# A change to a kernel

A Trainium2 kernel in raw Bass. Each change is traced through the code before it is run; then its result is given, and at the end why.

## The inputs

From the reference program:

~~~python
kernel_name = 'mk_decoder_preln_d2_seqx_r8_7fca3c'
~~~

The reference program's inputs, by name, type and shape:

~~~text
x: float32 [4, 256, 128]
ctx_1024: float32 [4, 256, 128]
mask_BxS2_ik0: int32 [4, 256]
L0_attn_wq: float32 [128, 128]
L0_attn_wk: float32 [128, 128]
L0_attn_wv: float32 [128, 128]
L0_xattn_Wq: float32 [128, 128]
L0_xattn_Wk: float32 [128, 128]
L0_xattn_Wv: float32 [128, 128]
L0_xattn_Wo: float32 [128, 128]
L0_xattn_W_bias: float32 [256, 256]
L0_ffn_w_gate: float32 [8, 128]
L0_ffn_w_in: float32 [8, 512, 128]
L0_ffn_w_out: float32 [8, 128, 512]
L1_attn_Wq: float32 [128, 128]
L1_attn_bq: float32 [128]
L1_attn_Wk: float32 [128, 128]
L1_attn_bk: float32 [128]
L1_attn_Wv: float32 [128, 128]
L1_attn_bv: float32 [128]
L1_attn_Wo: float32 [128, 128]
L1_attn_bo: float32 [128]
L1_xattn_WQ: float32 [128, 128]
L1_xattn_WK: float32 [128, 128]
L1_xattn_WV: float32 [128, 128]
L1_xattn_WO: float32 [128, 128]
L1_ffn_Wg: float32 [4, 128, 4]
L1_ffn_bg: float32 [4, 4]
L1_ffn_W1: float32 [4, 128, 512]
L1_ffn_b1: float32 [4, 512]
L1_ffn_W2: float32 [4, 512, 128]
L1_ffn_b2: float32 [4, 128]
~~~

## The kernel

This version passes the check below. Parts that the changes do not touch are left out, as marked.

~~~python
import concourse.bass as bass
from concourse import mybir
from contextlib import ExitStack
B, T, D = 4, 256, 128
H, DH = 16, 8
P = 128
NT = B * T // P
TPB = T // P
HALF = B * T // 2
HPG = 4
G = H // HPG
QUAD = P // HPG
MAXROW = 3 * DH
# ... lines 14 to 19 stand in the diff
        self.engine, self.semaphore, self.base, self.n = engine, semaphore, 0, 0
    def mark(self, instruction):
        instruction.then_inc(self.semaphore, 1)
        self.n += 1
    def wait(self):
        self.engine.wait_ge(self.semaphore, self.base + self.n)
    def step(self, instruction):
        self.mark(instruction)
        self.wait()
# ... lines 29 to 34 left out
def decoder_kernel(nc, w, out):
    f32, f32r, bf16 = mybir.dt.float32, mybir.dt.float32r, mybir.dt.bfloat16
    ALU, ACT, AX = mybir.AluOpType, mybir.ActivationFunctionType, mybir.AxisListType
    ds = bass.ds
    ctx = ExitStack()
    with ctx:
        def sb(name, shape, dt=f32):
            return ctx.enter_context(nc.sbuf_tensor(name, shape, dt))
# ... lines 43 to 45 left out
        ident = sb("ident", [P, P])
        identb = sb("identb", [P, P], bf16)
        trib = sb("trib", [P, TPB + 1, P], bf16)
        one_row = sb("one_row", [P, 1])
# ... lines 50 to 67 left out
        selr = sb("selr", [P, 2, G, 2, P], f32r)
# ... lines 69 to 71 left out
        k1hi = sb("k1hi", [P, B * T], f32r)
        k1lo = sb("k1lo", [P, B * T], f32r)
# ... lines 74 to 83 left out
        expbT = sb_early("expbT", [P, TPB, T])
        ek = sb_early("ek", [P, TPB, B, D])
# ... lines 86 to 101 left out
        bigr = sb("bigr", [P, 8192], f32r)
        ps = ctx.enter_context(nc.psum_tensor("ps", [P, 8, 512], f32))
# ... lines 104 to 107 left out
                xn[:, :, :].rearrange("p (a t) d -> p a (t d)", a=2))
        rot2 = tuple(big[:, n:n + 1024].rearrange("p (a n) -> p a n", a=2) for n in (1024, 7168))
# ... lines 110 to 118 stand in the diff
        oT = big[:, 6144:7168].rearrange("p (g t) -> p g t", g=G)
# ... lines 120 to 159 left out
        S = {}
        def s(name):
            if name not in S:
                S[name] = sem(name)
            return S[name]
# ... lines 165 to 167 left out
        block = ctx.enter_context(nc.Block())
# ... lines 169 to 199 stand in the diff
                sp.dma_start(dst, src).then_inc(s("ld_" + name), 16)
# ... lines 201 to 222 left out
            load("ff1", b1[:, :, :], w["b1"])
            load("ff1", b2[:, :], w["b2"])
            load("ff1", tie1[:, :, :], w["tie1"].partition_broadcast(P))
# ... lines 226 to 251 stand in the diff
                sp.wait_ge(s("final"), hf + 1)
                sp.dma_start(rows[:, n, :], x[:, n, :]).then_inc(s("stored"), 16)
            sp.wait_ge(s("stored"), 32)
        @block.gpsimd
        def _(pool):
            own = OwnOrder(pool, s("pool_own"))
            pool.sem_inc(s("ff1_pad"), 2)
            pool.memset(halfs[:, :], -0.5).then_inc(s("const"), 1)
# ... lines 260 to 269 stand in the diff
                own.step(pool.tensor_scalar(vare[:, n], mv[:, n, 1], LN_EPS, None, ALU.add))
                pool.tensor_tensor(rstd[:, n], vare[:, n], halfs[:, n], ALU.pow).then_inc(s("ln_rstd"), 1)
            def attention_values(L, vals):
                with pool.Fori(0, B) as b:
                    for g in range(G):
                        pool.wait_ge(s(L + "_pv"), G * b + g + 1)
                        pool.tensor_copy(vaug[:, :, HPG * g:HPG * g + HPG, 0:DH],
                                         vals[:, ds(TPB * b, TPB), HPG * DH * g:HPG * DH * (g + 1)]
                                         .rearrange("p k (h d) -> p k h d", d=DH)).then_inc(s(L + "_vaug"), 1)
            for hf in range(2):
                rstds("at0", hf)
            for n, a in enumerate((1, 0)):
                pool.wait_ge(s("at0_rot"), 4 + 2 * (n + 1))
                pool.tensor_tensor(rot1[1][:, a, :], rot1[1][:, a, :], rot2[1][:, a, :], ALU.add).then_inc(s("at0_sum1"), 1)
            pool.wait_ge(s("ctx_mx"), 1)
            for k in range(TPB):
                pool.tensor_tensor(ek[:, k, :, :], ek[:, k, :, :],
                                   ctx_max[:, 2, k:k + 1, :].broadcast_to([P, B, D]), ALU.subtract).then_inc(s("ctx_kd"), 1)
            pool.wait_ge(s("ld_xa0"), 32)
            pool.tensor_tensor(expbT[:, :, :], wbiasT[:, :, :], wbiasT[:, :, :], ALU.subtract).then_inc(s("ctx_kd"), 1)
# ... lines 290 to 327 left out
            def values(b):
                i = b % 2
                pool.wait_ge(s("at1_qe"), TPB * (b + 1))
                if b >= 2:
                    pool.wait_ge(s("at1_kv"), b - 1)
                for t in range(TPB):
                    for a in range(2):
                        last = pool.tensor_scalar(rv[:, i, t, a * D:a * D + D], qkv[:, i, t, 2 * D:3 * D],
                                                  sincos[:, t, a:a + 1], None, ALU.mult)
                last.then_inc(s("at1_rv"), 1)
# ... lines 338 to 352 left out
            def round_(r):
                for u in range(2 * E1):
# ... lines 355 to 358 left out
                    pool.tensor_tensor(cur[:, c], cur[:, c], yw[:, u % 2, :], ALU.add).then_inc(s("ff1_pad"), 1)
            with pool.Fori(0, R1) as r:
                round_(r)
# ... lines 362 to 369 stand in the diff
            act.sem_inc(s("ff1_ctev"), 1)
            act.sem_inc(s("ff1_cwb"), 1)
# ... lines 372 to 374 left out
            def evacuate_xnT(L, hf, bank=None):
                act.wait_ge(s("ln_xT"), ln(L, 2) + hf + 1)
                act.activation(xnT[:, hf * HALF:hf * HALF + HALF], ps[:, bank or 6 + hf, :], ACT.Copy
                               ).then_inc(s("ln_xnT"), 1)
            def context(tiles):
                for n in tiles:
                    b, jt = n // TPB, n % TPB
                    act.wait_ge(s("ctx_pe"), n + 1)
# ... lines 383 to 397 stand in the diff
                    act.activation(qhi[:, a, hf * HALF:hf * HALF + HALF], rot1[hf][:, a, :], ACT.Copy
                                   ).then_inc(s("at0_hi"), 1)
            context(range(NT // 2))
            for hf in range(2):
                evacuate_xnT("at0", hf)
            for hf in range(2):
                act.wait_ge(s("at0_v"), hf + 1)
# ... lines 405 to 419 stand in the diff
                act.activation(weights[:, c], ps[:, 2 * hf, :], ACT.Copy).then_inc(s("xa0_dne"), 1)
# ... lines 421 to 459 stand in the diff
                evacuate_xnT("xa0", hf)
                act.wait_ge(s("xa0_q"), hf + 1)
                act.activation(gate_q[:, hf * HALF:hf * HALF + HALF], ps[:, 4 + hf, :], ACT.Tanh, scale=0.5
                               ).then_inc(s("xa0_th"), 1)
            for k in range(2):
                act.wait_ge(s("we_pe"), 4 * (k + 1))
                act.activation(we0[:, 4 * k:4 * k + 4, :], ps[:, 4 + k, :].rearrange("p (e d) -> p e d", d=D),
                               ACT.Copy).then_inc(s("we_ev"), 1)
            for hf in range(2):
                evacuate_xnT("ff0", hf)
            for hf in range(2):
                act.wait_ge(s("ctx_k1"), hf + 1)
                act.activation(k1hi[:, hf * HALF:hf * HALF + HALF], ps[:, 6 + hf, :], ACT.Copy).then_inc(s("ctx_hi"), 1)
# ... lines 473 to 484 left out
            for n in range(NT):
# ... lines 486 to 488 left out
                for e in range(E0 // 2):
                    last = act.activation(prod[:, n % 2, e, :], ps[:, 2 * (n % 2), e * D:e * D + D], ACT.Copy,
                                          scale=cw[:, n * E0 + e:n * E0 + e + 1])
# ... lines 492 to 495 left out
            def exponentials(b):
                act.wait_ge(s("at1_sub"), b + 1)
                act.activation(qkv[:, b % 2, :, 0:2 * D], qkv[:, b % 2, :, 0:2 * D], ACT.Exp).then_inc(s("at1_ex"), 1)
            def queries(b):
# ... lines 500 to 503 left out
                act.activation(qT[:, b % 2, 1, :], ps[:, 6, 0:T], ACT.Copy, scale=-1.0, bias=1.0).then_inc(s("at1_qTe"), 1)
# ... lines 505 to 511 left out
            for b in range(B):
                if b + 2 < B:
                    exponentials(b + 2)
# ... lines 515 to 525 stand in the diff
                act.activation(cwb[:, u % 8, :], ps[:, 6, :], ACT.Copy).then_inc(s("ff1_cwb"), 1)
            def gelus(U, u):
                for c in range(FC):
# ... lines 529 to 531 left out
                    act.activation(gel[:, c, :], ps[:, c, :], ACT.Gelu_apprx_tanh,
                                   bias=b1[:, u % E1, c:c + 1]).then_inc(s("ff1_gel"), 1)
# ... lines 534 to 536 left out
            def gate_rows(Hf, hf, bank=7):
                act.wait_ge(s("ff1_ct"), Hf + 1)
                act.activation(cwT[:, hf, :], ps[0:2 * E1, bank, :], ACT.Copy).then_inc(s("ff1_ctev"), 1)
# ... lines 540 to 562 left out
        def _(dve):
# ... lines 564 to 566 left out
                dve.sem_inc(s(L + "_red"), 2)
                dve.sem_inc(s(L + "_mrg"), 1)
                dve.sem_inc(s(L + "_on"), 1)
                dve.sem_inc(s(L + "_res"), TPB)
# ... lines 571 to 603 left out
            def rotated_rest(n, a):
                dve.wait_ge(s("at0_hi"), n + 1)
                v.tensor_tensor(qlo[:, a, 0:HALF], rot1[0][:, a, :], qhi[:, a, 0:HALF].bitcast(f32), ALU.subtract
                                ).then_inc(s("at0_lo"), 1)
# ... lines 608 to 615 left out
            dve.wait_ge(s("ctx_ev"), NT)
# ... lines 617 to 620 left out
            def reciprocal_weights(hf):
                c = slice(hf * HALF, hf * HALF + HALF)
# ... lines 623 to 652 stand in the diff
                        dve.wait_ge(s(L + "_rs"), TPB * b + t + 1)
                        on = v.tensor_tensor(oN[:, t, :].rearrange("p (h d) -> p h d", d=DH), o[:, :, 0:DH],
                                             rs[:, t, :].unsqueeze(2).broadcast_to([P, H, DH]), ALU.mult)
                        if causal:
# ... lines 657 to 661 left out
                            v.scalar_tensor_tensor(oN[:, t, :], odif[:, t, :], maskf[:, ds(TPB * b + t, 1)],
                                                   oN[:, t, :], ALU.mult, ALU.add).then_inc(s(L + "_on"), 1)
                        else:
                            on.then_inc(s(L + "_on"), 1)
# ... lines 666 to 679 stand in the diff
            ln_normalise("xa0", 1)
            for hf in range(2):
                c = slice(hf * HALF, hf * HALF + HALF)
# ... lines 683 to 686 left out
            for hf in range(2):
                dve.wait_ge(s("xa0_o"), hf + 1)
                xb = x[:, 4 * hf:4 * hf + 4, :]
# ... lines 690 to 782 left out
            def outputs(b):
                for t in range(TPB):
                    dve.wait_ge(s("at1_out"), TPB * b + t + 1)
                    if b >= 1 and t == 0:
                        dve.wait_ge(s("at1_aT"), b)
                    own.step(v.tensor_scalar(part[:, :, :], ps[:, 2:4, 0:D + H], sincos[:, t, 0:1], None, ALU.mult))
                    v.scalar_tensor_tensor(comb[:, :, :], ps[:, 2:4, D + H:2 * (D + H)], sincos[:, t, 1:2],
                                           part[:, :, :], ALU.mult, ALU.add).then_inc(s("at1_comb"), 1)
                    dve.wait_ge(s("at1_comb"), TPB * b + t + 1)
                    z = comb[:, :, D:D + H]
                    own.step(v.tensor_scalar(z, z, Z_EPS, None, ALU.max))
                    own.step(v.reciprocal(z, z))
                    own.step(v.tensor_tensor(att2[:, :, :].rearrange("p a (h d) -> p a h d", d=DH),
                                             comb[:, :, 0:D].rearrange("p a (h d) -> p a h d", d=DH),
                                             z.unsqueeze(3).broadcast_to([P, 2, H, DH]), ALU.mult))
                    v.tensor_tensor(att[:, t, :], att2[:, 0, :], att2[:, 1, :], ALU.add).then_inc(s("at1_att"), 1)
# ... lines 799 to 809 left out
            for hf in range(2):
                dve.wait_ge(s("at1_wo"), hf + 1)
                xb = x[:, 4 * hf:4 * hf + 4, :]
# ... lines 813 to 820 left out
            own.wait()
            for hf in range(2):
                c = slice(hf * HALF, hf * HALF + HALF)
                dve.wait_ge(s("xa1_hi"), hf + 1)
                v.tensor_tensor(qlo[:, 0, c], ps[:, hf, :], qhi[:, 0, c].bitcast(f32), ALU.subtract
                                ).then_inc(s("xa1_lo"), 1)
# ... lines 827 to 831 left out
            def gate_a(Hf, r, bank=7):
                dve.wait_ge(s("ff1_lg"), Hf + 1)
                gates_before(ps[:, bank, 0:4 * E1].rearrange("p (n e) -> p n e", e=E1),
                             bg1[:, ds(r, 1), :].broadcast_to([P, 4, E1]), tie1[:, :, :], 4, E1
                             ).then_inc(s("ff1_dif"), 1)
            def first_gates():
# ... lines 838 to 844 stand in the diff
                own.step(v.scalar_tensor_tensor(cw[:, 0:m], dif[:, 0:m], 1.0, selh[:, 0:m], ALU.add, ALU.mult))
                own.step(v.tensor_copy(cwr[:, 0:m], cw[:, 0:m]))
# ... lines 847 to 865 left out
            def add_experts(hf):
                dve.wait_ge(s("fin_T"), hf + 1)
                xb = x[:, 4 * hf:4 * hf + 4, :]
# ... lines 869 to 895 left out
            dve.wait_ge(s("ln_xnT"), ln("ff1", 2) + 2)
# ... lines 897 to 903 left out
        @block.tensor
# ... lines 905 to 911 stand in the diff
                    n = 4 * hf + i
                    pe.wait_ge(s("ln_xn"), ln(L, NT) + n + 1)
                    last = pe.transpose(ps[:, bank or 6 + hf, i * P:i * P + P], xn[:, n, :], ident[:, :])
                last.then_inc(s("ln_xT"), 1)
            def context(tiles):
                for n in tiles:
                    if n >= 2:
                        pe.wait_ge(s("ctx_ev"), n - 1)
                    pe.matmul(ps[:, 4 + n % 2, 0:3 * D], ctxT[:, n * P:n * P + P], wctx[:, 0:3, :], start=True, stop=True
                              ).then_inc(s("ctx_pe"), 1)
            def rotary_projections(hf):
                c = slice(hf * HALF, hf * HALF + HALF)
                for n, k in enumerate((2, 3, 0, 1)):
                    if hf:
                        pe.wait_ge(s("at0_rot"), n + 1)
# ... lines 927 to 933 left out
            pe.wait_ge(s("ln_xnT"), ln("at0", 2) + 1)
            rotary_projections(0)
            for hf in range(2):
                pe.wait_ge(s("ln_xnT"), ln("at0", 2) + hf + 1)
                for n in range(4):
                    tile = 4 * hf + n
# ... lines 940 to 1058 stand in the diff
                for a, src in enumerate((ek, ekv)):
                    for bl in range(2):
                        for t in range(TPB):
# ... lines 1062 to 1073 stand in the diff
                transpose_xn("xa0", hf)
                pe.wait_ge(s("ln_xnT"), ln("xa0", 2) + hf + 1)
# ... lines 1076 to 1096 left out
                last = pe.matmul(ps[:, 4, n * E0:n * E0 + E0], xnT[:, n * P:n * P + P], wgate0[:, :], start=True, stop=True)
            last.then_inc(s("ff0_lg"), 1)
# ... lines 1099 to 1105 stand in the diff
                                     start=(k == 0), stop=(k == TPB - 1))
            last.then_inc(s("ctx_vm"), 1)
# ... lines 1108 to 1127 left out
            def keys_values(b):
# ... lines 1129 to 1141 left out
                for a in range(2):
                    for t in range(TPB):
                        keys = (qkv[:, i, t, D:2 * D], kc[:, i, t, :])[a]
# ... lines 1145 to 1172 left out
            pe.wait_ge(s("at1_aTe"), B)
            for hf in range(2):
                for n in range(4):
# ... lines 1176 to 1190 stand in the diff
                for n in range(4):
# ... lines 1192 to 1200 left out
            def first_logits():
# ... lines 1202 to 1210 stand in the diff
                hf, e = u // E1, u % E1
                c = slice(hf * HALF, hf * HALF + HALF)
# ... lines 1213 to 1277 left out
def shape_constants():
# ... lines 1279 to 1302 left out
    head = np.arange(D) // DH
# ... lines 1304 to 1352 left out
~~~

## The check

Each version is built for the chip and then run in the instruction-level simulator with its race detector on. The run must end, and the outputs must be finite and agree with the reference within bounds. A version can fail by a data race, a semaphore race, a deadlock, NaN or inf, wrong values, a read of memory that it has not written, or a refusal by the build. The simulator fills memory that was never written with NaN and refuses most reads of bytes that still belong to an earlier tile.

## Change 1, to the kernel above

~~~diff
--- before.py
+++ after.py
@@ -14,6 +14,7 @@
 E0, F0 = 8, 512
 E1, F1, R1 = 4, 512, 4
 FC = F1 // P
+FIRST_BANKS = (6, 7, 4, 5)
 LN_EPS, Z_EPS = 1e-5, 1e-6
 class OwnOrder:
     def __init__(self, engine, semaphore):
@@ -110,9 +111,7 @@
         ctx_max = big[:, 6144:6912].rearrange("p (m k d) -> p m k d", m=3, k=TPB)
         qhi = bigr[:, 0:2048].rearrange("p (a n) -> p a n", a=2)
         qlo = bigr[:, 2048:4096].rearrange("p (a n) -> p a n", a=2)
-        qs = sb("qs", [P, G, T], f32r)
-        ks = sb("ks", [P, G, T], f32r)
-        km = bigr[:, 4096:8192].rearrange("p (h t) -> p h t", h=H)
+        qk = sb("qk", [P, G, 2, T], f32r)
         vaug = sb("vaug", [P, TPB, H, QUAD])
         nmax = sb("nmax", [P, TPB, G, P])
         prob = big[:, 0:4096].rearrange("p (s n) -> p s n", s=8)
@@ -169,31 +168,26 @@
         def wait(engine, semaphore, value):
             if not isinstance(value, int) or value > 0:
                 engine.wait_ge(semaphore, value)
-        def there(b):
-            return not isinstance(b, int) or b >= 0
-        AFT_STEP = H + 2
+        AFT_SLOT = 2
+        STACK_SLOTS = {13: (1, 0), 15: (1, 1), 3: (0, 2), 9: (0, 3)}
+        STACKED_SLOTS = {14: (1, 0), 0: (0, 1), 4: (0, 2), 10: (0, 3)}
         def place(t):
             return TPB - 1 - t
-        def pipelined(engine, step, before_first=None, before_loop=None, beside={}):
-            def batch(b, first, follow):
+        def stacked(table, k, b):
+            ahead, g = table.get(k, (0, 0))
+            if k in table and 1 <= b + ahead < B:
+                return b + ahead, g
+            return None
+        def pipelined(slot, beside={}):
+            for b in range(B + 1):
                 for k in range(H):
-                    if not first:
-                        step(H + k, b - 1, follow)
-                    step(k, b, follow)
-            for k in range(H // 2 - 1, H):
-                step(k, -1, True)
-            if before_first:
-                before_first()
-            batch(0, True, True)
-            if before_loop:
-                before_loop()
-            with engine.Fori(1, B - 1) as b:
-                batch(b, False, True)
-            batch(B - 1, False, False)
-            for k in range(H, 2 * H):
-                step(k, B - 1, None)
-                if k in beside:
-                    beside[k]()
+                    slot(k, b)
+                    if b == B and k in beside:
+                        beside[k]()
+        def lagging(k, b, lag):
+            h = k - lag
+            b, h = (b, h) if h >= 0 else (b - 1, h + H)
+            return (b, h) if 0 <= b < B else None
         @block.sync
         def _(sp):
             def load(name, dst, src):
@@ -226,26 +220,9 @@
             load("ff1", sel_e[:, :, :], w["sel_e"])
             load("ff0", wi0[:, :, :, :], w["wi0"])
             load("ff0", wo0[:, :, :, :], w["wo0"])
-            def attention_keys(L):
-                def keys(b, g):
-                    if g % 2 == 0:
-                        sp.wait_ge(s(L + "_ksev"), 1 + 2 * b + g // 2 + 1)
-                        sp.sem_inc(s("keys_stacked"), 1)
-                    sp.wait_ge(s(L + "_s"), H * b + HPG * g + HPG)
-                    for j in range(HPG):
-                        rows = slice(QUAD * j, QUAD * j + QUAD)
-                        sp.dma_start(km[rows, HPG * g + j, :].bitcast(f32), ks[rows, g, :].bitcast(f32)
-                                     ).then_inc(s(L + "_km%d" % g), 16)
-                for g in range(G):
-                    keys(0, g)
-                with sp.Fori(1, B) as b:
-                    for g in range(G):
-                        keys(b, g)
-            attention_keys("at0")
             sp.wait_ge(s("we_pe"), E0)
             load("w1", w1f, w["w1"])
             load("w1", w2f, w["w2"])
-            attention_keys("xa1")
             rows = out.rearrange("(n p) d -> p n d", p=P)
             for hf in range(2):
                 n = slice(4 * hf, 4 * hf + 4)
@@ -260,10 +237,9 @@
             pool.memset(mean_w[:, :], 1.0 / T).then_inc(s("const"), 1)
             pool.memset(nmax[:, :, :, :], 0.0).then_inc(s("const"), 1)
             pool.memset(vaug[:, :, :, :], 0.0).then_inc(s("const"), 1)
-            pool.memset(km[:, :, :].bitcast(f32), 0.0).then_inc(s("const"), 1)
+            pool.wait_ge(s("const"), 4)
+            pool.memset(vaug[:, :, :, DH:DH + 1], 1.0).then_inc(s("const"), 1)
             pool.wait_ge(s("const"), 5)
-            pool.memset(vaug[:, :, :, DH:DH + 1], 1.0).then_inc(s("const"), 1)
-            pool.wait_ge(s("const"), 6)
             def rstds(L, hf):
                 n = slice(4 * hf, 4 * hf + 4)
                 pool.wait_ge(s("ln_mv"), ln(L, NT) + 4 * hf + 4)
@@ -362,8 +338,6 @@
         @block.scalar
         def _(act):
             for L in ("at0", "xa1"):
-                act.sem_inc(s(L + "_qsev"), 2)
-                act.sem_inc(s(L + "_ksev"), 1)
                 act.sem_inc(s(L + "_exp"), 2)
                 act.sem_inc(s(L + "_oT"), 1)
             act.sem_inc(s("ff1_gel"), 4)
@@ -383,15 +357,13 @@
                     act.activation(ek[:, jt, b, :], ps[:, 4 + n % 2, 0:D], ACT.Copy)
                     act.activation(ekv[:, jt, b, :], ps[:, 4 + n % 2, D:2 * D], ACT.Copy)
                     act.activation(v1_tok[:, n, :], ps[:, 4 + n % 2, 2 * D:3 * D], ACT.Copy).then_inc(s("ctx_ev"), 1)
-            def stacked_keys(L, b, gg, bank=7):
-                act.wait_ge(s(L + "_kstk"), 2 * b + gg + 1)
-                for g in (2 * gg, 2 * gg + 1):
-                    wait(act, s(L + "_km%d" % g), 16 * HPG * b)
-                act.activation(ks[:, 2 * gg:2 * gg + 2, :], ps[:, bank, :].rearrange("p (g t) -> p g t", g=2),
-                               ACT.Identity, bias=one_row[:, :]).then_inc(s(L + "_ksev"), 1)
-            def first_stacked_keys(L):
-                for gg in range(2):
-                    stacked_keys(L, 0, gg, 7 - gg)
+            def evacuate_stack(L, b, g, bank=6):
+                act.wait_ge(s(L + "_stk"), G * b + g + 1)
+                act.activation(qk[:, g, :, :], ps[:, bank, :].rearrange("p (a t) -> p a t", a=2),
+                               ACT.Identity, bias=one_row[:, :]).then_inc(s(L + "_stkev"), 1)
+            def evacuate_first_stacks(L):
+                for g in range(G):
+                    evacuate_stack(L, 0, g, FIRST_BANKS[g])
             def rotated(hf):
                 for n, a in enumerate((1, 0)):
                     act.wait_ge(s(("at0_sum", "at0_sum1")[hf]), n + 1)
@@ -405,15 +377,13 @@
                 act.activation(v_tok[:, 4 * hf:4 * hf + 4, :], ps[:, 6 + hf, :].rearrange("p (n d) -> p n d", d=D),
                                ACT.Copy).then_inc(s("at0_vev"), 1)
             rotated(0)
-            context(range(NT // 2, NT // 2 + 2))
-            first_stacked_keys("at0")
-            context(range(NT // 2 + 2, NT))
-            def before_at0_scores():
-                rotated(1)
-                act.wait_ge(s("ctx_kd"), TPB)
-                act.activation(ek[:, :, :, :], ek[:, :, :, :], ACT.Exp).then_inc(s("ctx_ek"), 1)
-                act.wait_ge(s("ctx_kd"), TPB + 1)
-                act.activation(expbT[:, :, :], expbT[:, :, :], ACT.Exp).then_inc(s("ctx_ek"), 1)
+            context(range(NT // 2, NT))
+            evacuate_first_stacks("at0")
+            rotated(1)
+            act.wait_ge(s("ctx_kd"), TPB)
+            act.activation(ek[:, :, :, :], ek[:, :, :, :], ACT.Exp).then_inc(s("ctx_ek"), 1)
+            act.wait_ge(s("ctx_kd"), TPB + 1)
+            act.activation(expbT[:, :, :], expbT[:, :, :], ACT.Exp).then_inc(s("ctx_ek"), 1)
             def evacuate_aft_sums(hf):
                 c = slice(hf * HALF, hf * HALF + HALF)
                 act.wait_ge(s("xa0_dn"), 2 * hf + 1)
@@ -421,39 +391,29 @@
                 act.wait_ge(s("xa0_dn"), 2 * hf + 2)
                 act.activation(ratio[:, c], ps[:, 2 * hf + 1, :], ACT.Copy, scale=0.5).then_inc(s("xa0_dne"), 1)
             def attention(L, causal):
-                def stacked_queries(b, g):
-                    act.wait_ge(s(L + "_qstk"), 2 * b + g // 2 + 1)
-                    act.activation(qs[:, g, :], ps[:, 6, (g % 2) * T:(g % 2) * T + T], ACT.Copy
-                                   ).then_inc(s(L + "_qsev"), 1)
-                def step(k, b, follow):
-                    if follow is None and not causal and k == AFT_STEP + 1:
+                def slot(k, b):
+                    if stack := stacked(STACKED_SLOTS, k, b):
+                        evacuate_stack(L, *stack)
+                    if b == B and not causal and k == AFT_SLOT + 1:
                         evacuate_aft_sums(0)
-                    if 7 <= k < H + 7:
-                        h = k - 7
-                        if there(b):
-                            act.wait_ge(s(L + "_s"), H + H * b + h + 1)
-                            if h % HPG == 0:
-                                act.wait_ge(s(L + "_pv"), G + G * b + h // HPG - 1)
-                            c = slice(P if causal else 0, TPB * T)
-                            act.activation(prob[:, h % 8, c], ps[:, 2 + h % 2, c], ACT.Exp, scale=DH ** -0.5
-                                           ).then_inc(s(L + "_exp"), 1)
-                    if k in (5, 7) and there(b):
-                        stacked_queries(b, 2 + k // 7)
-                    if k in (12, 15) and follow:
-                        stacked_queries(b + 1, k // 15)
-                    if k in (8, 15) and follow and there(b):
-                        stacked_keys(L, b + 1, int(k == 15))
-                    if k in (17, 25) and there(b):
-                        gg = k // 8 - 2
-                        act.wait_ge(s(L + "_pv"), G + G * b + 2 * gg + 2)
+                    if head := lagging(k, b, 7):
+                        bb, h = head
+                        act.wait_ge(s(L + "_s"), H * bb + h + 1)
+                        if h % HPG == 0:
+                            act.wait_ge(s(L + "_pv"), G + G * bb + h // HPG - 1)
+                        c = slice(P if causal else 0, TPB * T)
+                        act.activation(prob[:, h % 8, c], ps[:, 2 + h % 2, c], ACT.Exp, scale=DH ** -0.5
+                                       ).then_inc(s(L + "_exp"), 1)
+                    if k in (1, 9) and b >= 1:
+                        gg = k // 8
+                        act.wait_ge(s(L + "_pv"), G + G * (b - 1) + 2 * gg + 2)
                         act.activation(oT[:, 2 * gg:2 * gg + 2, :], ps[:, 4, :].rearrange("p (g t) -> p g t", g=2),
                                        ACT.Copy).then_inc(s(L + "_oT"), 1)
-                    if causal and k == 30 and there(b):
-                        act.wait_ge(s(L + "_onT"), b + 1)
+                    if causal and k == 14 and b >= 1:
+                        act.wait_ge(s(L + "_onT"), b)
                         act.activation(oNT[:, :, :], ps[:, 7, 0:TPB * P].rearrange("p (t n) -> p t n", t=TPB),
                                        ACT.Copy).then_inc(s(L + "_onTev"), 1)
-                pipelined(act, step, None if causal else before_at0_scores,
-                          beside={H + 9: lambda: evacuate_xnT("ff1", 0, 1)} if causal else {})
+                pipelined(slot, {9: lambda: evacuate_xnT("ff1", 0, 1)} if causal else {})
             attention("at0", False)
             evacuate_aft_sums(1)
             for hf in range(2):
@@ -515,11 +475,11 @@
                 if b + 1 < B:
                     queries(b + 1)
                 result(b)
-            first_stacked_keys("xa1")
             for hf in range(2):
                 evacuate_xnT("xa1", hf)
                 act.wait_ge(s("xa1_q"), hf + 1)
                 act.activation(qhi[:, 0, hf * HALF:hf * HALF + HALF], ps[:, hf, :], ACT.Copy).then_inc(s("xa1_hi"), 1)
+            evacuate_first_stacks("xa1")
             attention("xa1", True)
             def spread_weights(U, u):
                 act.wait_ge(s("ff1_bcd"), U + 1)
@@ -623,30 +583,36 @@
                 dve.wait_ge(s("xa0_dne"), 2 * hf + 1)
                 v.reciprocal(weights[:, c], weights[:, c]).then_inc(s("xa0_rec"), 1)
             def attention(L, causal, next_layer, beside={}):
-                def step(k, b, follow):
-                    if not there(b):
-                        return
-                    if follow is None and k == AFT_STEP:
+                def slot(k, b):
+                    p = b - 1
+                    if b == B and k == AFT_SLOT:
                         dve.wait_ge(s(L + "_res"), TPB + 2 * TPB)
                         ln_stats(next_layer, 0)
-                    if follow is None and not causal and k == AFT_STEP + 1:
+                    if b == B and not causal and k == AFT_SLOT + 1:
                         reciprocal_weights(0)
-                    if follow is None and k == AFT_STEP + 1:
+                    if b == B and k == AFT_SLOT + 1:
                         ln_normalise(next_layer, 0)
-                    if k < H:
+                    if b < B:
                         dve.wait_ge(s(L + "_mx"), H * b + k + 1)
                         g, j = k // HPG, k % HPG
                         col = QUAD * j + MAXROW
                         v.tensor_reduce(nmax[:, :, g, col:col + 1],
                                         ps[:, k % 2, :].rearrange("p (t k) -> p t k", t=TPB), AX.X, ALU.max,
                                         negate=True).then_inc(s(L + "_red"), 1)
-                    if k in (5, 9, 13, 17):
-                        g = (k - 5) // 4
-                        dve.wait_ge(s(L + "_t"), G * b + g + 1)
-                        v.tensor_tensor(qs[:, g, :], ps[:, 5, 0:T], qs[:, g, :].bitcast(f32), ALU.add
+                    if k % HPG == 1 and (group := lagging(k, b, 5)):
+                        bb, g = group[0], group[1] // HPG
+                        dve.wait_ge(s(L + "_t"), G * bb + g + 1)
+                        v.tensor_tensor(qk[:, g, 0, :], ps[:, 5, 0:T], qk[:, g, 0, :].bitcast(f32), ALU.add
                                         ).then_inc(s(L + "_mrg"), 1)
-                    if k in (27, 28):
-                        t = k - 27
+                    if k in (11, 12) and p >= 0:
+                        t = k - 11
+                        outputs(p, t)
+                    if causal and k == 15 and p >= 0:
+                        dve.wait_ge(s(L + "_wo"), p + 1)
+                        xb = x[:, ds(TPB * p, TPB), :]
+                        v.tensor_tensor(xb, xb, ps[:, 7, 0:TPB * D].rearrange("p (t d) -> p t d", t=TPB), ALU.add
+                                        ).then_inc(s(L + "_res"), TPB)
+                def outputs(b, t):
                         dve.wait_ge(s(L + "_o"), TPB * b + t + 1)
                         o = ps[:, 7, :].rearrange("p (h c) -> p h c", c=QUAD)
                         v.reciprocal(rs[:, t, :].unsqueeze(2), o[:, :, DH:DH + 1]).then_inc(s(L + "_rs"), 1)
@@ -666,14 +632,9 @@
                             dve.wait_ge(s(L + "_on"), 1 + TPB * b + t + 1)
                             xb = x[:, ds(TPB * b + t, 1), :]
                             v.tensor_tensor(xb, xb, oN[:, t:t + 1, :], ALU.add).then_inc(s(L + "_res"), 1)
-                    if causal and k == 31:
-                        dve.wait_ge(s(L + "_wo"), b + 1)
-                        xb = x[:, ds(TPB * b, TPB), :]
-                        v.tensor_tensor(xb, xb, ps[:, 7, 0:TPB * D].rearrange("p (t d) -> p t d", t=TPB), ALU.add
-                                        ).then_inc(s(L + "_res"), TPB)
-                pipelined(dve, step, beside=beside)
+                pipelined(slot, beside)
                 dve.wait_ge(s(L + "_res"), TPB * B + TPB)
-            dve.wait_ge(s("const"), 6)
+            dve.wait_ge(s("const"), 5)
             attention("at0", False, "xa0")
             ln_stats("xa0", 1)
             reciprocal_weights(1)
@@ -838,7 +799,7 @@
                 dve.wait_ge(s("ln_xnT"), ln("ff1", 2) + 1)
                 split_cur(0)
                 gate_a(0, 0, 6)
-            attention("xa1", True, "ff1", {H + 12: first_gates})
+            attention("xa1", True, "ff1", {12: first_gates})
             def gate_b(Hf):
                 m = 4 * E1
                 dve.wait_ge(s("ff1_th"), Hf + 1)
@@ -905,7 +866,6 @@
         def _(pe):
             for L in ("at0", "xa1"):
                 pe.sem_inc(s(L + "_pv"), G)
-                pe.sem_inc(s(L + "_s"), H)
             pe.sem_inc(s("ff1_dn"), 2)
             def transpose_xn(L, hf, bank=None):
                 for i in range(4):
@@ -940,119 +900,127 @@
                     last = pe.matmul(ps[:, 6 + hf, n * D:n * D + D], xnT[:, tile * P:tile * P + P], w0[:, 4, :],
                                      start=True, stop=True)
                 last.then_inc(s("at0_v"), 1)
-            def stack(side, b, g, bank, hi, lo, done):
-                o = ps[:, bank, (g % 2) * T:(g % 2) * T + T]
-                pe.matmul(o, selr[:, side, g, 0, :], hi[:, ds(b * T, T)], start=True, stop=False)
-                last = pe.matmul(o, selr[:, side, g, 1, :], lo[:, ds(b * T, T)], start=False, stop=True)
-                if g % 2:
-                    last.then_inc(done, 1)
-            def stack_first_keys(L, k_hi, k_lo):
-                for g in range(G):
-                    stack(1, 0, g, 7 - g // 2, k_hi, k_lo, s(L + "_kstk"))
-            context(range(NT // 2, NT // 2 + 2))
-            pe.wait_ge(s("at0_vev"), 2)
-            pe.wait_ge(s("at0_lo"), 1)
-            stack_first_keys("at0", qhi[:, 1, :], qlo[:, 1, :])
-            context(range(NT // 2 + 2, NT))
+            context(range(NT // 2, NT))
             rotary_projections(1)
-            def attention(L, causal, k_hi, k_lo, before_first=None, before_loop=None, aft_sums=None,
-                          beside={}):
-                def stack_queries(b, g):
+            def attention(L, causal, k_hi, k_lo, half_ready, aft_sums=None, beside={}):
+                sides = ((qhi[:, 0, :], qlo[:, 0, :]), (k_hi, k_lo))
+                def stack(b, g, bank=6):
+                    if g == 0 and b * T % HALF == 0:
+                        pe.wait_ge(*half_ready[b * T // HALF])
+                    if b > 0:
+                        pe.wait_ge(s(L + "_stkev"), G * b + g)
+                    rows, c = slice(QUAD * g, QUAD * g + QUAD), slice(b * T, b * T + T)
+                    for side, (hi, lo) in enumerate(sides):
+                        o = ps[:, bank, side * T:side * T + T]
+                        pe.matmul(o, selr[rows, side, g, 0, :], hi[rows, c], start=True, stop=False)
+                        last = pe.matmul(o, selr[rows, side, g, 1, :], lo[rows, c], start=False, stop=True)
+                    last.then_inc(s(L + "_stk"), 1)
+                def head_rows(h):
+                    j = h % HPG
+                    return slice(QUAD * j, QUAD * j + QUAD)
+                def max_scores(b, h):
+                    if h % HPG == 0:
+                        pe.wait_ge(s(L + "_stkev"), G * b + h // HPG + 1)
+                    pe.wait_ge(s(L + "_red"), H * b + h + 1)
+                    rows, g = head_rows(h), h // HPG
+                    for t in range(TPB):
+                        at = place(t) * T
+                        yield pe.matmul(ps[:, h % 2, at:at + T], qk[rows, g, 0, t * P:t * P + P], qk[rows, g, 1, :],
+                                        start=(t == 0 or not causal), stop=not causal)
+                def exp_scores(b, h):
+                    if h % HPG == 0:
+                        pe.wait_ge(s(L + "_mrg"), 1 + G * b + h // HPG + 1)
+                    pe.wait_ge(s(L + "_exp"), H * b + h + 1)
+                    rows, g = head_rows(h), h // HPG
+                    for t in range(TPB):
+                        at, first = place(t) * T, P if causal and t else 0
+                        yield pe.matmul(ps[:, 2 + h % 2, at + first:at + T], qk[rows, g, 1, t * P:t * P + P],
+                                        qk[rows, g, 0, first:T], start=(t == 0 or not causal), stop=not causal)
+                def max_masks(h):
+                    for t in range(TPB):
+                        at = place(t) * T
+                        last = pe.matmul(ps[:, h % 2, at + t * P:at + T], identb[:, :], trib[:, 0:TPB - t, :],
+                                         start=False, stop=(t == TPB - 1))
+                    return last
+                def exp_masks(h):
+                    for t in range(TPB):
+                        at = place(t) * T
+                        last = pe.matmul(ps[:, 2 + h % 2, at + t * P:at + t * P + P], identb[:, :],
+                                         trib[:, TPB, :], start=False, stop=(t == TPB - 1))
+                    return last
+                def scores(k, b):
+                    new = max_scores(b, k) if b < B else iter(())
+                    head = lagging(k, b, 7)
+                    old = exp_scores(*head) if head else iter(())
+                    last_new = last_old = None
+                    for t in range(TPB):
+                        last_new, last_old = next(new, None), next(old, None)
+                    if causal and b < B:
+                        last_new = max_masks(k)
+                    if causal and head:
+                        last_old = exp_masks(head[1])
+                    if b < B:
+                        last_new.then_inc(s(L + "_mx"), 1)
+                    if head:
+                        last_old.then_inc(s(L + "_s"), 1)
+                def transposed_maxima(b, g):
+                    pe.wait_ge(s(L + "_red"), 2 + H * b + HPG * g + HPG)
+                    pe.wait_ge(s(L + "_mrg"), G * b + g + 1)
+                    for t in range(TPB):
+                        last = pe.transpose(ps[:, 5, t * P:t * P + P], nmax[:, place(t), g, :], ident[:, :])
+                    last.then_inc(s(L + "_t"), 1)
+                def values(b, g):
+                    pe.wait_ge(s(L + "_vaug"), G * b + g + 1)
                     if g % 2 == 0:
-                        pe.wait_ge(s(L + "_qsev"), G * b + g + 2)
-                    stack(0, b, g, 6, qhi[:, 0, :], qlo[:, 0, :], s(L + "_qstk"))
-                def stack_keys(b, g):
-                    if g % 2 == 0:
-                        pe.wait_ge(s(L + "_ksev"), 2 * b + g // 2 + 1)
-                        wait(pe, s(L + "_on"), 1 + TPB * (b - 2 + g // 2))
-                        if causal:
-                            wait(pe, s(L + "_res"), TPB + TPB * (b - 2 + g // 2))
-                    stack(1, b, g, 7, k_hi, k_lo, s(L + "_kstk"))
-                def step(k, b, follow):
-                    now = there(b)
-                    if aft_sums and follow is None and k == AFT_STEP:
-                        pe.wait_ge(s(L + "_red"), 2 + H * B)
-                        aft_sums(0)
-                    if k < H and now:
-                        h = k
-                        if h % HPG == 0:
-                            pe.wait_ge(s(L + "_km%d" % (h // HPG)), 16 * HPG * (b + 1))
-                        if h % HPG == 0:
-                            pe.wait_ge(s(L + "_qsev"), 2 + G * b + h // HPG + 1)
-                        pe.wait_ge(s(L + "_red"), H * b + h + 1)
-                        for t in range(TPB):
-                            at = place(t) * T
-                            last = pe.matmul(ps[:, h % 2, at:at + T], qs[:, h // HPG, t * P:t * P + P], km[:, h, :],
-                                             start=True, stop=not causal)
-                            if causal:
-                                last = pe.matmul(ps[:, h % 2, at + t * P:at + T], identb[:, :], trib[:, 0:TPB - t, :],
-                                                 start=False, stop=True)
-                        last.then_inc(s(L + "_mx"), 1)
-                    if k in (5, 9, 13, 17) and now:
-                        g = (k - 5) // 4
-                        pe.wait_ge(s(L + "_red"), 2 + H * b + HPG * g + HPG)
-                        pe.wait_ge(s(L + "_mrg"), G * b + g + 1)
-                        for t in range(TPB):
-                            last = pe.transpose(ps[:, 5, t * P:t * P + P], nmax[:, place(t), g, :], ident[:, :])
-                        last.then_inc(s(L + "_t"), 1)
-                    if 7 <= k < H + 7 and now:
-                        h = k - 7
-                        if h % HPG == 0:
-                            pe.wait_ge(s(L + "_mrg"), 1 + G * b + h // HPG + 1)
-                        pe.wait_ge(s(L + "_exp"), H * b + h + 1)
-                        for t in range(TPB):
-                            at = place(t) * T
-                            last = pe.matmul(ps[:, 2 + h % 2, at:at + T], km[:, h, t * P:t * P + P], qs[:, h // HPG, :],
-                                             start=True, stop=not causal)
-                            if causal:
-                                last = pe.matmul(ps[:, 2 + h % 2, at + t * P:at + t * P + P], identb[:, :],
-                                                 trib[:, TPB, :], start=False, stop=True)
-                        last.then_inc(s(L + "_s"), 1)
-                    if 12 <= k < 28 and k % HPG < TPB and now:
-                        g, t = (k - 12) // HPG, k % HPG
-                        if t == 0:
-                            pe.wait_ge(s(L + "_vaug"), G * b + g + 1)
-                            if g % 2 == 0:
-                                pe.wait_ge(s(L + "_oT"), TPB * b + g // 2 + 1)
-                            pe.wait_ge(s(L + "_exp"), 2 + H * b + HPG * g + HPG)
+                        pe.wait_ge(s(L + "_oT"), TPB * b + g // 2 + 1)
+                    pe.wait_ge(s(L + "_exp"), 2 + H * b + HPG * g + HPG)
+                    for t in range(TPB):
                         for j in range(HPG):
                             h = HPG * g + j
                             first = P if causal and t else 0
                             last = pe.matmul(ps[QUAD * j:QUAD * j + QUAD, 4, (g % 2) * T + first:(g % 2) * T + T],
                                              vaug[:, t, h, :], prob[:, h % 8, place(t) * T + first:place(t) * T + T],
                                              start=(t == 0), stop=(t == TPB - 1))
-                        if t == TPB - 1:
-                            last.then_inc(s(L + "_pv"), 1)
-                    if k in (3, 4) and now:
-                        stack_queries(b, k - 1)
-                    if k in (9, 10) and follow:
-                        stack_queries(b + 1, k - 9)
-                    if k in (7, 8) and follow and now:
-                        stack_keys(b + 1, k - 7)
-                    if k == 15 and follow and now:
-                        stack_keys(b + 1, 2)
-                        stack_keys(b + 1, 3)
-                    if k == 27 and now:
+                    last.then_inc(s(L + "_pv"), 1)
+                def token_rows(b, t):
+                    if t == 0:
                         pe.wait_ge(s(L + "_oT"), 1 + 2 * b + 2)
-                    if k in (27, 28) and now:
-                        t = k - 27
-                        pe.wait_ge(s(L + "_ksev"), 1 + 2 * b + {True: 5, False: 4, None: 2}[follow])
-                        pe.wait_ge(s(L + "_on"), TPB * b + t + 1)
-                        for g in range(G):
-                            last = pe.transpose(ps[:, 7, g * P:g * P + P], oT[:, g, t * P:t * P + P], ident[:, :])
-                        last.then_inc(s(L + "_o"), 1)
-                    if causal and k == 30 and now:
+                        if causal:
+                            pe.wait_ge(s(L + "_res"), TPB + TPB * b)
+                    pe.wait_ge(s(L + "_on"), TPB * b + t + 1)
+                    for g in range(G):
+                        last = pe.transpose(ps[:, 7, g * P:g * P + P], oT[:, g, t * P:t * P + P], ident[:, :])
+                    last.then_inc(s(L + "_o"), 1)
+                def projected(b, k):
+                    if k == 14:
                         pe.wait_ge(s(L + "_on"), 1 + TPB * b + TPB)
                         for t in range(TPB):
                             last = pe.transpose(ps[:, 7, t * P:t * P + P], oN[:, t, :], ident[:, :])
                         last.then_inc(s(L + "_onT"), 1)
-                    if causal and k == 31 and now:
+                    else:
                         pe.wait_ge(s(L + "_onTev"), b + 1)
                         for t in range(TPB):
                             last = pe.matmul(ps[:, 7, t * D:t * D + D], oNT[:, t, :], wx1[:, 1, :],
                                              start=True, stop=True)
                         last.then_inc(s(L + "_wo"), 1)
-                pipelined(pe, step, before_first, before_loop, beside)
+                def slot(k, b):
+                    if aft_sums and b == B and k == AFT_SLOT:
+                        pe.wait_ge(s(L + "_red"), 2 + H * B)
+                        aft_sums(0)
+                    scores(k, b)
+                    if next_stack := stacked(STACK_SLOTS, k, b):
+                        stack(*next_stack)
+                    if k % HPG == 1 and (group := lagging(k, b, 5)):
+                        transposed_maxima(group[0], group[1] // HPG)
+                    if k % HPG == 0 and (group := lagging(k, b, 12)):
+                        values(group[0], group[1] // HPG)
+                    if k in (11, 12) and b >= 1:
+                        token_rows(b - 1, k - 11)
+                    if causal and k in (14, 15) and b >= 1:
+                        projected(b - 1, k)
+                for g in range(G):
+                    stack(0, g, FIRST_BANKS[g])
+                pipelined(slot, beside)
             def aft_sums(hf):
                 pe.wait_ge(s("ctx_ek"), 2)
                 pe.wait_ge(s("ctx_ekv"), 1)
@@ -1062,12 +1030,10 @@
                             last = pe.matmul(ps[:, 2 * hf + a, bl * T:bl * T + T], src[:, t, 2 * hf + bl, :],
                                              expbT[:, t, :], start=(t == 0), stop=(t == TPB - 1))
                     last.then_inc(s("xa0_dn"), 1)
-            pe.wait_ge(s("at0_ksev"), 1 + 2)
-            pe.wait_ge(s("at0_lo"), 2)
-            attention("at0", False, qhi[:, 1, :], qlo[:, 1, :],
-                      lambda: (pe.wait_ge(s("at0_rot"), 8), pe.wait_ge(s("ctx_ev"), NT)),
-                      lambda: pe.wait_ge(s("at0_lo1"), 2),
-                      aft_sums)
+            pe.wait_ge(s("at0_vev"), 2)
+            pe.wait_ge(s("at0_rot"), 8)
+            pe.wait_ge(s("ctx_ev"), NT)
+            attention("at0", False, qhi[:, 1, :], qlo[:, 1, :], ((s("at0_lo"), 2), (s("at0_lo1"), 2)), aft_sums)
             aft_sums(1)
             pe.wait_ge(s("ld_xa0"), 32)
             for hf in range(2):
@@ -1099,7 +1065,7 @@
             for hf in range(2):
                 pe.matmul(ps[:, 6 + hf, :], wctx[:, 3, :], ctxT[:, hf * HALF:hf * HALF + HALF], start=True, stop=True
                           ).then_inc(s("ctx_k1"), 1)
-            pe.wait_ge(s("const"), 6)
+            pe.wait_ge(s("const"), 5)
             for b in range(B):
                 for k in range(TPB):
                     last = pe.matmul(ps[:, 5, b * D:b * D + D], mean_w[:, :], v1_tok[:, TPB * b + k, :],
@@ -1176,15 +1142,12 @@
                     r = 4 * hf + n
                     last = pe.matmul(ps[:, hf, n * D:n * D + D], attT[:, r * P:r * P + P], wo1[:, :], start=True, stop=True)
                 last.then_inc(s("at1_wo"), 1)
-            stack_first_keys("xa1", k1hi[:, :], k1lo[:, :])
             pe.wait_ge(s("ld_xa1"), 64)
-            pe.wait_ge(s("xa1_ksev"), 1 + 2)
             for hf in range(2):
                 transpose_xn("xa1", hf)
                 pe.wait_ge(s("ln_xnT"), ln("xa1", 2) + hf + 1)
                 pe.matmul(ps[:, hf, :], wx1[:, 0, :], xnT[:, hf * HALF:hf * HALF + HALF], start=True, stop=True
                           ).then_inc(s("xa1_q"), 1)
-            pe.wait_ge(s("xa1_lo"), 1)
             cur = xnT
             def logits(Hf, hf, r, bank=7):
                 pe.wait_ge(s("ff1_ctev"), Hf + 1)
@@ -1202,9 +1165,9 @@
                 pe.wait_ge(s("ld_ff1"), 6 * 16)
                 pe.wait_ge(s("ln_xnT"), ln("ff1", 2) + 1)
                 logits(0, 0, 0, 6)
-            attention("xa1", True, k1hi[:, :], k1lo[:, :],
-                      lambda: pe.wait_ge(s("xa1_lo"), 2),
-                      beside={H + 8: lambda: transpose_xn("ff1", 0, 1), H + 11: first_logits})
+            pe.wait_ge(s("xa1_lo"), 2)
+            attention("xa1", True, k1hi[:, :], k1lo[:, :], ((s("xa1_lo"), 1), (s("xa1_lo"), 2)),
+                      beside={8: lambda: transpose_xn("ff1", 0, 1), 11: first_logits})
             pe.wait_ge(s("w1_lo"), 2 * E1)
             def up(U, u):
                 u = u % (2 * E1)
~~~

### Trace

1. Hunks in order.
- `FIRST_BANKS = (6, 7, 4, 5)` is new.
- `qs`, `ks`, `km` give way to `qk` [P, G, 2, T], side 0 queries and side 1 keys.
- `pipelined` becomes an unrolled loop of `B + 1` batches by 16 slots, with `STACK_SLOTS`, `STACKED_SLOTS`, `stacked` and `lagging`.
- Sync loses the `km` copies and the `keys_stacked` increments.
- GpSimd loses the `km` memset, so `const` ends at 5.
- ScalarE gets `evacuate_stack` (semaphores `stk`, `stkev`), reordered set-up, and `slot`.
- VectorE gets `slot` and `outputs`, and merges into `qk[:, g, 0, :]`.
- TensorE loses the initial `_s` increment, contracts over 32 rows, interleaves the two score products, and stacks into bank 6 after the first batch.
- The `xa1` set-up moves its stacks behind the query projection.

2. `const`: are there still enough increments? The memset of ones waits for 4, and its own increment makes 5. VectorE and TensorE now wait for 5. The removed memset took its increment with it, so the count agrees.

3. Does adding `one_row` to the query side spoil values? `evacuate_stack` applies `bias=one_row[:, :]` to both sides. If row `MAXROW` holds 1 on both, every score in `max_scores` rises by 1. The reduction stores -(max+1), and the merge adds that to the query's 1, giving -max. `exp_scores` multiplies it by the key's 1. The extra 1 cancels; the constant's contents are left out.

4. Is the 32-row contraction legal and complete? Group g covers heads 4g to 4g+3, which are dimensions 32g to 32g+31, exactly `rows = slice(QUAD * g, ...)`. For a head, `head_rows` selects quadrant j of `qk`, which the old `km` isolated with zeros. Start partitions are 0, 32, 64, 96. Both operands of each product use the same rows, so the operands are legal.

5. Causal accumulation: does a second start erase a first product before its mask? For t = 0, `start=True` clears the bank; t = 1 has `start=False` and lands in other columns, whose bits are clear, so it overwrites. Masks then add. The Trainium skill's PSUM page says a first-flag clears bits over the whole bank in the written quadrants, and only one is issued per head here. In `exp_scores`, t = 1 writes columns 128 to 255, t = 0 writes 256 to 511, and ScalarE reads from 128. All read columns are written.

6. Does a later stack overwrite live `qk`? For b = 1, g = 0 the stack is at slot 13 of batch 0, while the last reader of group 0 is `exp_scores` for head 3 at slot 10. Group 1 ends at slot 14 and stacks at 15. Group 2 ends at slot 2 of the next batch and stacks at 3. Group 3 ends at 6 and stacks at 9. ScalarE waits on `stk`, incremented by the later TensorE instruction; matmuls complete in program order, so these overwrites are ordered.

7. Slot waits, for a cycle. With `_s` no longer pre-incremented, ScalarE waits `H * bb + h + 1`, met by the same slot's increment on TensorE. At TensorE slot 13, head 6 needs `exp` 7, which is 2 plus five exponentials, finished by ScalarE slot 11. `values(0, 0)` at slot 12 needs 6, from ScalarE slot 10. The last batch stops at `lagging` None. No cycle appears. Whether some omitted line waits on `keys_stacked` cannot be seen.

8. First stacks against banks reused by the pipeline. TensorE issues `stack(0, g, FIRST_BANKS[g])`, so g = 0, 1, 2, 3 fill banks 6, 7, 4, 5. ScalarE evacuates in that order, raising `stkev` to 1, 2, 3, 4. Stacks with b = 0 wait on no `stkev`.

9. When is bank 4 next written? `values(0, 0)` runs at slot 12, after `max_scores(0, 12)` has waited for `stkev` 4. Bank 4 needed 3, so it is covered. Bank 6 is next written at slot 13, behind the wait for `stkev` 4; bank 7 is written later still.

10. When is bank 5 next written? The slot says `if k % HPG == 1 and (group := lagging(k, b, 5))`. For b = 0, k = 1 gives None; k = 5 gives (0, 0). So `transposed_maxima(0, 0)` at slot 5 transposes into `ps[:, 5, ...]`. Bank 5 still holds the stack of g = 3, whose reader finishes at `stkev` 4. What has TensorE waited for by then? Slot 0: `stkev` 1. Slot 4: `stkev` 2. Slot 5 itself: `red` 6 and `mrg` 1. Slot 8 would be the first wait for 3, and slot 12 the first for 4.

11. Can those other waits carry the order indirectly? `red` starts at 2, and value 6 means VectorE reduced heads 0 to 3; each reduction waits only for `mx`, which TensorE raised. `mrg` 1 is the initial increment. No exponential is required before slot 9, since `exp` starts at 2 and `exp_scores` starts at slot 7. So in slots 0 to 5 the only word from ScalarE is `stkev` 2, covering banks 6 and 7. The third and fourth evacuations are separate, later ScalarE instructions. FIFO issue there does not push order backwards to an earlier count.

12. Could VectorE have seen later ScalarE work before its attention? In `xa1`, printed lines show it waiting on `xa1_hi`, which ScalarE raises before `evacuate_first_stacks("xa1")`. In `at0`, omitted lines may carry a wait on `rotated(1)`, but the printed ones show `at0_hi` only for half 0 and `ctx_ev`, both before the evacuations. So the read of bank 5 by `evacuate_stack(L, 0, 3, 5)` and the transpose into bank 5 have no order. The skill's PSUM page also makes a same-bank TensorE write and ScalarE read a collision.

13. Remaining places. In `token_rows` the causal wait for `res` protects bank 7 across batches. `oT` counts follow slots 1 and 9, matching values at slots 0 and 8. The aft sums wait for `red` 2 + H * B before touching banks 0 and 1.

14. Weighing: arithmetic, accumulation and later stacks hold. The unguarded reuse of bank 5 at slot 5 stands, first in `at0` and again in `xa1`. Four reductions usually give ScalarE time, so values may well come out right, but a detector that follows waits should report it. The forecast is a data race on PSUM bank 5.

Verdict before the run: it fails with a data race (chance of passing: 22 in 100).

### Result

The version failed with a data race.

~~~text
PsumBankConflict: PSUM bank conflict (core 0): PE WRITE(ps) and the earlier Activation READ(ps) both use PSUM bank 5, partitions 0-31, and nothing orders them: the earlier instruction is Activation instruction #37 and engine PE is only synchronized with Activation instructions through #35.
Prior Instruction I-455 : ACT Activation wait:S[at0_stk]>=4 out=[dt.float32r@qk_set+1536:[[2048, 128], [1, 512]]] in=[dt.float32@ps_set+2560:[[4096, 128], [1, 512]], dt.float32@one_row_set:[[1, 128], [1, 1]], 1, 0] func=ActivationFunctionType.Identity  update:S[at0_stkev]++1
Current Instruction I-3092 :  PE Matmult wait:S[at0_mrg]>=1 out=[dt.float32@ps_set+2560:[[4096, 128], [1, 128]]] in=[dt.float32@ident_set:[[128, 128], [1, 128]], dt.float32@nmax_set+512:[[1024, 128], [1, 128]]] start_tensor_calc=True stop_tensor_calc=True is_transpose=True tile_size=(128, 128) tile_position=(0, 0) 
~~~

## Trying a fix

Steps 10 and 11 found it: TensorE I-3092, the slot 5 transpose, waits for `at0_mrg` 1 and knows ScalarE only through #35, `stkev` 2. I-455 is #37, the bank 5 evacuation raising `stkev` to 4. The first `transposed_maxima` of each layer needs that count.

~~~diff
--- before.py
+++ after.py
@@ -965,4 +965,6 @@
                         last_old.then_inc(s(L + "_s"), 1)
                 def transposed_maxima(b, g):
+                    if b == 0 and g == 0:
+                        pe.wait_ge(s(L + "_stkev"), G)
                     pe.wait_ge(s(L + "_red"), 2 + H * b + HPG * g + HPG)
                     pe.wait_ge(s(L + "_mrg"), G * b + g + 1)
~~~

The wait puts all four first evacuations before the first transpose into bank 5, in `at0` and `xa1` alike. It cannot deadlock: the four stacks are issued before slot 0, and ScalarE evacuates them before its slots. The fifth `stkev` increment needs the stack of slot 13, so it follows this wait. The remaining risk is a fault hidden behind the first, in the causal accumulation or the left-out lines; the recount of banks and counts finds none. Chance of passing: 85 in 100.

The patched version passed the check.

The run passed, so four evacuations waited for before the first transpose are enough in the simulator; the patched version was not run on a chip. The patch cures the fault and keeps the whole change. Slots 0 to 4 can still overlap the third and fourth evacuations. The same wait placed just before `pipelined(slot, beside)` would hold those slots back too. That `xa1` alone would fail without it is not proven.

## Why change 1 failed

The rule that decides the case is on the Trainium skill's PSUM page: a TensorE write and a ScalarE read of one bank and quadrant need a semaphore between them. By that page an overlap on a chip raises `PSUM_COLLISION`, and the colliding read mostly returns wrong data. Whether the two would overlap on a chip was not measured.

Before the change the first stacks used banks 7 and 6 only, and in `at0` `pe.wait_ge(s("ctx_ev"), NT)` covered the ScalarE reads of bank 5 in `context`.

The trace in hindsight. The forecast of a data race on bank 5 was right, and steps 10 and 11 decided it.

Step 12 left open whether an omitted VectorE line waits on `rotated(1)`; the message settles it for `at0`, since nothing ordered the pair. The same gap in `xa1`, named in steps 12 and 14, was not run without the wait, but the repaired line serves both layers. Step 3 rested on the unseen constant and step 7 on an unseen user of `keys_stacked`. The patched version passed with those parts unchanged, which settles both for the simulator.

To carry over. When a set-up stage is spread over more PSUM banks, find for each bank the next writer on another engine and check that it is ordered after that bank's own evacuation. A wait for that evacuation's count or a later one gives the order, and so does a chain of waits through another engine. An earlier count of the same semaphore does not.
